# A change to a kernel

A Trainium2 kernel in Tile for eight cores. Each change is traced through the code before it is run; then its result is given, and at the end why.

## The inputs

From the reference program:

~~~python
kernel_name = 'mk_flamingo_gated_d1_seqx_r2_9a1a53'
~~~

The reference program's inputs, by name, type and shape, before any split over the cores:

~~~text
x: bfloat16 [8, 512, 512]
ctx_1024: bfloat16 [8, 512, 512]
g_xattn: bfloat16 [1]
g_ffn: bfloat16 [1]
L0_xattn_w_sim: bfloat16 [1536]
L0_xattn_b_sim: bfloat16 [1]
L0_xattn_W_qv: bfloat16 [2048, 512]
L0_xattn_b_qv: bfloat16 [512]
L0_ffn_Wq: bfloat16 [512, 512]
L0_ffn_Wk: bfloat16 [512, 512]
L0_ffn_Ws: bfloat16 [512, 40]
L0_ffn_Wd: bfloat16 [512, 40]
L0_ffn_Wv: bfloat16 [5, 512, 64]
L0_ffn_Wo: bfloat16 [5, 64, 512]
~~~

## The kernel

This version passes the check below.

~~~python
import concourse.bass as bass
import concourse.tile as tile
from concourse import mybir
from concourse.libnrt import get_dma_mask_from_physical, logical_to_physical_core_id, PhysicalAddress
from concourse.masks import make_identity
BF = mybir.dt.bfloat16
F32 = mybir.dt.float32
ALU = mybir.AluOpType
ACTF = mybir.ActivationFunctionType
AX = mybir.AxisListType
ENG = mybir.EngineType
NT, D, H, E_, DH = 4, 512, 8, 5, 64
SHIFT = 35.0
def input_shard_spec():
    b = ("core_a", "core_b", "hbm")
    return {"x": (b, None, None), "ctx_1024": (b, None, None)}
def kernel(tc, ins, outs):
    nc = tc.nc
    out = outs[0]
    x, ctx = ins["x"], ins["ctx_1024"]
    with (
        tc.sbuf_pool(name="const", bufs=1) as cp,
        tc.sbuf_pool(name="work", bufs=2) as wp,
        tc.sbuf_pool(name="stat", bufs=4) as sp,
        tc.psum_pool(name="pst", bufs=2) as pst,
        tc.psum_pool(name="psa", bufs=2) as psa,
    ):
        x_sb = cp.tile([128, NT, D], BF, name="x_sb")
        c_sb = cp.tile([128, NT, D], BF, name="c_sb")
        x_v = x[0].rearrange("(p n) d -> p n d", n=NT)
        c_v = ctx[0].rearrange("(p n) d -> p n d", n=NT)
        wrow = cp.tile([12, 128], BF, name="wrow")
        bq = cp.tile([1, D], BF, name="bq")
        gg = cp.tile([128, 2], BF, name="gg")
        for t, v in ((x_sb, x_v), (c_sb, c_v)):
            for n in range(0, NT, 2):
                nc.sync.dma_start(t[:, n], v[:, n])
                nc.scalar.dma_start(t[:, n + 1], v[:, n + 1])
        nc.sync.dma_start(wrow[:], ins["L0_xattn_w_sim"].rearrange("(c p) -> c p", p=128))
        nc.sync.dma_start(gg[:, 0:1], ins["g_xattn"].rearrange("(o d) -> o d", o=1).broadcast_to([128, 1]))
        wqv = cp.tile([128, 4, NT, D], BF, name="wqv")
        wqv_src = ins["L0_xattn_W_qv"].rearrange("(a c p) d -> a p c d", a=4, p=128)
        nc.sync.dma_start(wqv[:, 0], wqv_src[0])
        nc.sync.dma_start(bq[:], ins["L0_xattn_b_qv"].rearrange("(o d) -> o d", o=1))
        nc.sync.dma_start(gg[:, 1:2], ins["g_ffn"].rearrange("(o d) -> o d", o=1).broadcast_to([128, 1]))
        for a in (3, 1, 2):
            nc.sync.dma_start(wqv[:, a], wqv_src[a])
        wv = cp.tile([128, NT, 400], BF, name="wv")
        for c in range(NT):
            nc.sync.dma_start(
                wv[:, c, 0:320].rearrange("p (e k) -> p e k", e=E_),
                ins["L0_ffn_Wv"][:, c * 128 : (c + 1) * 128, :].rearrange("e p k -> p e k"),
            )
        nc.sync.dma_start(wv[:, :, 320:360], ins["L0_ffn_Ws"].rearrange("(c p) g -> p c g", p=128))
        nc.sync.dma_start(wv[:, :, 360:400], ins["L0_ffn_Wd"].rearrange("(c p) g -> p c g", p=128))
        wqk = cp.tile([128, 2, NT, D], BF, name="wqk")
        nc.sync.dma_start(wqk[:, 0], ins["L0_ffn_Wq"].rearrange("(c p) d -> p c d", p=128))
        nc.sync.dma_start(wqk[:, 1], ins["L0_ffn_Wk"].rearrange("(c p) d -> p c d", p=128))
        wo = cp.tile([128, 3, D], BF, name="wo")
        wo_src = ins["L0_ffn_Wo"].rearrange("e k d -> (e k) d")
        nc.sync.dma_start(wo[:, 0:2, :], wo_src[0:256].rearrange("(c p) d -> p c d", p=128))
        nc.sync.dma_start(wo[0:64, 2, :], wo_src[256:320])
        warm = cp.tile([128, D], BF, name="warm")
        idf = cp.tile([128, 128], F32, name="idf")
        ident = cp.tile([128, 128], BF, name="ident")
        ones_r = cp.tile([1, 128], F32, name="ones_r")
        ones_b = cp.tile([128, 128], BF, name="ones_b")
        v_sb = cp.tile([128, NT, H, 65], BF, name="v_sb")
        mhalf = cp.tile([128, 1], F32, name="mhalf")
        nshift = cp.tile([128, 1], F32, name="nshift")
        dummy = cp.tile([128, 1], F32, name="dummy")
        wcol = cp.tile([128, 12], F32, name="wcol")
        w1b = cp.tile([128, 4], BF, name="w1b")
        e_sb = cp.tile([128, NT, D], BF, name="e_sb")
        eT = cp.tile([128, NT, D], BF, name="eT")
        cT = cp.tile([128, NT, D], BF, name="cT")
        epT = cp.tile([128, NT, D], BF, name="epT")
        tg = cp.tile([128, 2], F32, name="tg")
        tbq = cp.tile([1, D], BF, name="tbq")
        w1s = cp.tile([128, NT, D], BF, name="w1s")
        w4s = cp.tile([128, NT, D], BF, name="w4s")
        w14 = w4s
        nm = cp.tile([128, NT], F32, name="nm")
        pT = cp.tile([128, NT, NT, 128], BF, name="pT")
        hqT = cT
        ehT = epT
        x2 = cp.tile([128, NT, D], F32, name="x2")
        xnT = cp.tile([128, NT, 4, 128], BF, name="xnT")
        qk = cp.tile([128, NT, 2, 4, 128], BF, name="qk")
        mask_o = cp.tile([128, NT, H, E_, 2], BF, name="mask_o")
        fin = cp.tile([128, NT, D], BF, name="fin")
        stage = cp.tile([128, 7, NT, D], BF, name="stage")
        pTx = cp.tile([128, NT, NT, H, 128], BF, name="pTx")
        def sl(it):
            return slice(it * 128, (it + 1) * 128)
        with tc.manual_schedule(engines={ENG.PE, ENG.Activation, ENG.DVE, ENG.Pool}):
            nc.vector.memset(warm[:], 0)
            make_identity(nc, idf[:])
            nc.vector.memset(mhalf[:], -0.5)
            nc.vector.memset(nshift[:], -SHIFT)
            nc.scalar.activation(dummy[:], mhalf[:], ACTF.Exp)
            nc.vector.memset(ones_r[:], 1.0)
            nc.vector.memset(ones_b[:], 1.0)
            nc.vector.memset(v_sb[:, :, :, 64:65], 1.0)
            nc.vector.tensor_copy(ident[:], idf[:])
            def warmup(n):
                for _ in range(n):
                    nc.tensor.matmul(wm[:], warm[:, 0:128], warm[:])
            wm = psa.tile([128, D], F32, name="wm", tag="a")
            warmup(9)
            def bn(src):
                st = sp.tile([128, 6], F32, name="st")
                nc.vector.bn_stats(st[:], src)
                return st
            def rstd(mv, n):
                rs = sp.tile([128, n], F32, name="rs")
                nc.gpsimd.tensor_scalar(rs[:], mv[:, :, 1], 1e-5, None, ALU.add)
                nc.gpsimd.tensor_tensor(rs[:], rs[:], mhalf[:, 0:1].to_broadcast([128, n]), ALU.pow)
                return rs
            def aggr(st):
                mv = sp.tile([128, 1, 2], F32, name="mv")
                nc.vector.bn_aggr(mv[:, 0], st[:])
                return mv[:, 0], rstd(mv, 1)
            def apply(it, mv, rs):
                n = it % 2
                nc.vector.tensor_scalar(
                    e_sb[:, it, :], x_sb[:, it, :], mv[:, n, 0:1], rs[:, n : n + 1], ALU.subtract, ALU.mult
                )
            mva = sp.tile([128, 2, 2], F32, name="mva")
            mvb = sp.tile([128, 2, 2], F32, name="mvb")
            b0 = bn(x_sb[:, 0, :])
            b1 = bn(x_sb[:, 1, :])
            nc.vector.bn_aggr(mva[:, 0], b0[:])
            b2 = bn(x_sb[:, 2, :])
            nc.vector.bn_aggr(mva[:, 1], b1[:])
            rsa = rstd(mva, 2)
            b3 = bn(x_sb[:, 3, :])
            nc.vector.bn_aggr(mvb[:, 0], b2[:])
            nc.vector.bn_aggr(mvb[:, 1], b3[:])
            rsb = rstd(mvb, 2)
            apply(0, mva, rsa)
            apply(1, mva, rsa)
            apply(2, mvb, rsb)
            apply(3, mvb, rsb)
            with tc.psum_pool(name="psE", bufs=4) as psE:
                wm = psE.tile([128, D], F32, name="wm2", tag="s")
                for it in range(NT):
                    tag, pool = ("t", pst) if it < 2 else ("a", psa)
                    pt = pool.tile([128, 4, 128], BF, name="ptc", tag=tag)
                    for c in range(4):
                        nc.tensor.transpose(pt[:, c, :], c_sb[:, it, c * 128 : (c + 1) * 128], ident[:])
                    nc.scalar.copy(cT[:, :, sl(it)], pt[:])
                    warmup(1)
                warmup(2)
                wps = psE.tile([128, 12], BF, name="wps", tag="s")
                nc.tensor.transpose(wps[:], wrow[:], ident[0:12, 0:12])
                nc.scalar.copy(wcol[:], wps[:])
                nc.scalar.copy(w1b[:], wps[:, 0:4])
                nc.scalar.activation(tg[:, 0:1], gg[:, 0:1], ACTF.Tanh)
                sims = []
                def sim_tile(it, cs):
                    if cs[0] == 0:
                        st_ = psE.tile([128, D], F32, name="sim", tag="s")
                        sims.append(st_)
                    for c in cs:
                        nc.tensor.matmul(sims[it][:], epT[:, c, sl(it)], cT[:, c, :], start=c == 0, stop=c == NT - 1)
                pts = []
                for c in range(NT):
                    tag, pool = ("t", pst) if c < 2 else ("a", psa)
                    pt = pool.tile([128, NT, 128], BF, name="pte", tag=tag)
                    pts.append(pt)
                    for it in range(NT):
                        nc.tensor.transpose(pt[:, it, :], e_sb[:, it, c * 128 : (c + 1) * 128], ident[:])
                    if c % 2 == 0:
                        nc.vector.tensor_scalar(
                            epT[:, c, :], pt[:], wcol[:, 8 + c : 9 + c], wcol[:, 4 + c : 5 + c], ALU.mult, ALU.add
                        )
                    else:
                        nc.scalar.activation(
                            epT[:, c, :], pt[:], ACTF.Identity, scale=wcol[:, 8 + c : 9 + c], bias=wcol[:, 4 + c : 5 + c]
                        )
                for it in range(NT):
                    sim_tile(it, (0,))
                for it in range(NT):
                    sim_tile(it, (1, 2, 3))
                for c in range(2):
                    nc.vector.tensor_copy(eT[:, c, :], pts[c][:])
                    nc.scalar.copy(eT[:, 2 + c, :], pts[2 + c][:])
                for c in range(NT):
                    nc.gpsimd.tensor_scalar(w1s[:, c, :], wqv[:, 0, c, :], tg[:, 0:1], None, ALU.mult)
                nc.gpsimd.tensor_scalar(tbq[:], bq[:], tg[0:1, 0:1], None, ALU.mult)
                e1 = psa.tile([128, NT], F32, name="e1", tag="a")
                for it in range(NT):
                    for c in range(NT):
                        nc.tensor.matmul(
                            e1[:, it : it + 1], eT[:, c, sl(it)], w1b[:, c : c + 1], start=c == 0, stop=c == NT - 1
                        )
                wm = psa.tile([128, D], F32, name="wm", tag="a")
                ps, ss, rcs, dgs = {}, {}, {}, {}
                def mx(it):
                    nc.vector.tensor_reduce(nm[:, it : it + 1], sims[it][:], AX.X, ALU.max, negate=True)
                def ex(it):
                    ps[it] = wp.tile([128, D], BF, name="p", bufs=4)
                    ss[it] = sp.tile([128, 1], F32, name="s")
                    nc.scalar.activation(ps[it][:], sims[it][:], ACTF.Exp, bias=nm[:, it : it + 1], accum_out=ss[it][:])
                def rc(it):
                    rcs[it] = sp.tile([128, 1], F32, name="r")
                    nc.vector.reciprocal(rcs[it][:], ss[it][:])
                def dg(it):
                    dgs[it] = wp.tile([128, 128], BF, name="dg")
                    nc.vector.tensor_scalar(dgs[it][:], ident[:], rcs[it][:], None, ALU.mult)
                def ptr(it):
                    tag, pool = ("t", pst) if it < 2 else ("s", psE)
                    pt = pool.tile([128, 4, 128], F32, name="ptp", tag=tag)
                    for c in range(4):
                        nc.tensor.matmul(pt[:, c, :], ps[it][:, c * 128 : (c + 1) * 128], dgs[it][:])
                    return pt
                for it in range(3):
                    mx(it)
                    ex(it)
                rc(0)
                dg(0)
                mx(3)
                ex(3)
                pt0 = ptr(0)
                warmup(1)
                nc.scalar.copy(pT[:, 0], pt0[:])
                rc(1)
                rc(2)
                dg(1)
                pt1 = ptr(1)
                dg(2)
                pt2 = ptr(2)
                z = cp.tile([128, NT], F32, name="z")
                nc.vector.tensor_tensor(z[:], e1[:], nm[:], ALU.subtract)
                rc(3)
                zm = cp.tile([128, 1], F32, name="zm")
                nc.vector.tensor_reduce(zm[:], z[:], AX.X, ALU.max)
                dg(3)
                zr = psa.tile([1, 128], F32, name="zr", tag="a")
                nc.tensor.matmul(zr[:], zm[:], idf[:])
                nc.vector.tensor_copy(pT[:, 1], pt1[:])
                pt3 = ptr(3)
                nc.scalar.copy(pT[:, 2], pt2[:])
                zx = cp.tile([1, 1], F32, name="zx")
                nc.vector.tensor_reduce(zx[:], zr[:], AX.X, ALU.max, negate=True)
                zb = psa.tile([128, 1], F32, name="zb", tag="a")
                nc.tensor.matmul(zb[:], ones_r[:], zx[:])
                nc.vector.tensor_copy(pT[:, 3], pt3[:])
                nz = cp.tile([128, 1], F32, name="nz")
                nc.vector.tensor_copy(nz[:], zb[:])
                u = cp.tile([128, NT], BF, name="u")
                nc.scalar.activation(u[:], z[:], ACTF.Exp, bias=nz[:])
                def hq_mm(dc, hf):
                    hs = slice(hf * 256, hf * 256 + 256)
                    hq = psE.tile([128, 2, 128], F32, name="hq", tag="s")
                    for jt in range(NT):
                        nc.tensor.matmul(
                            hq[:], c_sb[:, jt, dc * 128 : (dc + 1) * 128], pT[:, 2 * hf : 2 * hf + 2, jt, :],
                            start=jt == 0, stop=jt == NT - 1,
                        )
                    nc.scalar.activation(
                        hqT[:, dc, hs], hq[:].rearrange("p a b -> p (a b)"), ACTF.Identity, scale=tg[:, 0:1]
                    )
                def eh(dc, hf):
                    hs = slice(hf * 256, hf * 256 + 256)
                    nc.vector.tensor_tensor(ehT[:, dc, hs], eT[:, dc, hs], hqT[:, dc, hs], ALU.mult)
                hq_mm(0, 0)
                hq_mm(1, 0)
                hb = psa.tile([128, 5], F32, name="hb", tag="a")
                for it in range(NT):
                    nc.tensor.matmul(hb[:, 4:5], ones_b[:], u[:, it : it + 1], start=it == 0, stop=it == NT - 1)
                for dc in range(NT):
                    for it in range(NT):
                        nc.tensor.matmul(
                            hb[:, dc : dc + 1], e_sb[:, it, dc * 128 : (dc + 1) * 128], u[:, it : it + 1],
                            start=it == 0, stop=it == NT - 1,
                        )
                rt = cp.tile([128, 1], F32, name="rt")
                nc.vector.reciprocal(rt[:], hb[:, 4:5])
                hcb = cp.tile([128, NT], F32, name="hcb")
                nc.vector.tensor_scalar(hcb[:], hb[:, 0:4], rt[:], tg[:, 0:1], ALU.mult, ALU.mult)
                hq_mm(2, 0)
                eh(0, 0)
                eh(1, 0)
                hq_mm(3, 0)
                for c in (2, 3, 0, 1):
                    nc.vector.tensor_scalar(w4s[:, c, :], wqv[:, 3, c, :], hcb[:, c : c + 1], None, ALU.mult)
                    if c >= 2:
                        nc.gpsimd.tensor_tensor(w14[:, c, :], w4s[:, c, :], w1s[:, c, :], ALU.add)
                eh(2, 0)
                eh(3, 0)
                for c in (0, 1):
                    nc.vector.tensor_tensor(w14[:, c, :], w4s[:, c, :], w1s[:, c, :], ALU.add)
                for dc in range(NT):
                    hq_mm(dc, 1)
                    eh(dc, 1)
                nc.scalar.activation(tg[:, 1:2], gg[:, 1:2], ACTF.Tanh)
            with tc.psum_pool(name="pss", bufs=2) as pss:
                hcqs, xns, ths, xvs, gls = {}, {}, {}, {}, {}
                def hcq_mm(it, parts=(0, 1, 2)):
                    for gi in parts:
                        src, w = ((hqT, wqv[:, 1]), (ehT, wqv[:, 2]), (eT, w14))[gi]
                        if gi == 0:
                            hcqs[it] = psa.tile([128, D], F32, name="hcq", tag="a")
                            nc.tensor.matmul(hcqs[it][:], ident[:], x_sb[:, it, :], start=True, stop=False)
                            nc.tensor.matmul(hcqs[it][:], ones_b[0:1, :], tbq[:], start=False, stop=False)
                        for c in range(NT):
                            nc.tensor.matmul(
                                hcqs[it][:], src[:, c, sl(it)], w[:, c, :], start=False, stop=gi == 2 and c == NT - 1
                            )
                lns = {}
                def ln2a(it):
                    mv, rs = aggr(bn(hcqs[it][:]))
                    nb = sp.tile([128, 1], F32, name="nb")
                    nc.vector.tensor_scalar(nb[:], mv[:, 0:1], -1.0, None, ALU.mult)
                    nc.gpsimd.tensor_tensor(nb[:], nb[:], rs[:], ALU.mult)
                    lns[it] = nb, rs
                def ln2b(it):
                    nb, rs = lns[it]
                    xns[it] = xn = wp.tile([128, D], BF, name="xn")
                    nc.scalar.activation(xn[:], hcqs[it][:], ACTF.Identity, bias=nb[:], scale=rs[:])
                def x2c(it):
                    nc.vector.tensor_copy(x2[:, it, :], hcqs[it][:])
                def xn_tr(it):
                    pt = pst.tile([128, 4, 128], BF, name="ptx", tag="t")
                    for c in range(4):
                        nc.tensor.transpose(pt[:, c, :], xns[it][:, c * 128 : (c + 1) * 128], ident[:])
                    nc.scalar.copy(xnT[:, it], pt[:])
                grp = {0: (0, 0, 2), 1: (0, 1, 2), 2: (2, 0, 1), 3: (3, 0, 1)}
                def xv_mm(it):
                    g, n, ng = grp[it]
                    if n == 0:
                        gls[g] = (
                            wp.tile([128, ng, 16, E_], F32, name="gl", tag=f"gl{ng}"),
                            wp.tile([128, ng, 8, E_], F32, name="th", tag=f"th{ng}"),
                        )
                    gl, th = gls[g]
                    pv = pst.tile([128, 400], F32, name="pv", tag="t")
                    for c in range(NT):
                        nc.tensor.matmul(pv[:], xnT[:, it, c, :], wv[:, c, :], start=c == 0, stop=c == NT - 1)
                    xvs[it] = xv = wp.tile([128, 320], BF, name="xv")
                    nc.scalar.copy(xv[:], pv[:, 0:320])
                    nc.scalar.activation(
                        th[:, n], pv[:, 320:360].rearrange("p (g e) -> p g e", e=E_), ACTF.Tanh, scale=0.5
                    )
                    nc.vector.tensor_copy(gl[:, n], pv[:, 320:400].rearrange("p (g e) -> p g e", e=E_))
                wves = {}
                def gates(g):
                    gl, th = gls[g]
                    ng = grp[g][2]
                    m1 = wp.tile([128, ng, 16], F32, name="m1", tag=f"m1{ng}")
                    nc.vector.tensor_reduce(m1[:], gl[:], AX.X, ALU.max)
                    nc.vector.tensor_scalar(th[:], th[:], 0.5, 0.5, ALU.mult, ALU.add)
                    eq = wp.tile([128, ng, 16, E_], F32, name="eq", tag=f"eq{ng}")
                    nc.vector.tensor_tensor(
                        eq[:], gl[:], m1[:].unsqueeze(3).to_broadcast([128, ng, 16, E_]), ALU.is_ge
                    )
                    nc.vector.scalar_tensor_tensor(eq[:], eq[:], -1e30, gl[:], ALU.mult, ALU.add)
                    m2 = wp.tile([128, ng, 16], F32, name="m2", tag=f"m2{ng}")
                    nc.vector.tensor_reduce(m2[:], eq[:], AX.X, ALU.max)
                    mk = wp.tile([128, ng, 8, E_], F32, name="mk", tag=f"mk{ng}")
                    nc.vector.tensor_tensor(
                        mk[:], gl[:, :, 0:8, :], m2[:, :, 0:8].unsqueeze(3).to_broadcast([128, ng, 8, E_]), ALU.is_ge
                    )
                    nc.vector.tensor_tensor(mk[:], mk[:], th[:], ALU.mult)
                    for n in range(ng):
                        nc.vector.tensor_tensor(
                            mask_o[:, g + n],
                            gl[:, n, 8:16, :].unsqueeze(3).to_broadcast([128, 8, E_, 2]),
                            m2[:, n, 8:16].unsqueeze(2).unsqueeze(3).to_broadcast([128, 8, E_, 2]),
                            ALU.is_ge,
                        )
                    wves[g] = wve = wp.tile([128, 8 * ng, E_, 2], BF, name="wve", tag=f"wve{ng}")
                    nc.vector.tensor_copy(
                        wve[:],
                        mk[:].rearrange("p t h e -> p (t h) e").unsqueeze(3).to_broadcast([128, 8 * ng, E_, 2]),
                    )
                def vmul(it):
                    xv, wve = xvs[it], wves[grp[it][0]]
                    h0 = grp[it][1] * 8
                    pr = wp.tile([128, E_, 8, DH], BF, name="pr")
                    for e in (4, 0, 1, 2, 3):
                        (nc.gpsimd if e == 4 else nc.vector).tensor_tensor(
                            pr[:, e].rearrange("p h (a b) -> p h a b", b=2),
                            xv[:, e * 64 : (e + 1) * 64].rearrange("p (a b) -> p a b", b=2).unsqueeze(1).to_broadcast([128, 8, 32, 2]),
                            wve[:, h0 : h0 + 8, e, :].unsqueeze(2).to_broadcast([128, 8, 32, 2]),
                            ALU.mult,
                        )
                    nc.vector.tensor_tensor(pr[:, 0:2], pr[:, 0:2], pr[:, 2:4], ALU.add)
                    nc.vector.tensor_tensor(pr[:, 0], pr[:, 0], pr[:, 1], ALU.add)
                    (nc.vector if it == 3 else nc.gpsimd).tensor_tensor(
                        v_sb[:, it, :, 0:64], pr[:, 0], pr[:, 4], ALU.add
                    )
                def qk_mm(it, a, eng):
                    pq = pst.tile([128, 4, 128], F32, name="pq", tag="t")
                    for hp in range(4):
                        for c in range(NT):
                            nc.tensor.matmul(
                                pq[:, hp, :], wqk[:, a, c, hp * 128 : (hp + 1) * 128], xnT[:, it, c, :],
                                start=c == 0, stop=c == NT - 1,
                            )
                    if eng is nc.scalar:
                        nc.scalar.copy(qk[:, it, a], pq[:])
                    else:
                        eng.tensor_copy(qk[:, it, a], pq[:])
                pTv = pTx[:].rearrange("p i j (hp par) n -> p i j par hp n", par=2)
                def score(it, jt):
                    sc = pss.tile([128, 2, 4, 128], F32, name="sc", tag="sc")
                    for hp in range(4):
                        for par in range(2):
                            ps_ = slice(par * 64, par * 64 + 64)
                            nc.tensor.matmul(sc[:, par, hp, :], qk[ps_, jt, 1, hp, :], qk[ps_, it, 0, hp, :])
                    nc.scalar.activation(pTv[:, it, jt], sc[:], ACTF.Exp, bias=nshift[:], scale=0.125)
                ats, cts = {}, {}
                def pvmul(it, a):
                    if a == 0:
                        ats[it] = (
                            wp.tile([128, H, DH], BF, name="an"),
                            wp.tile([128, H, E_, 2], BF, name="mo"),
                            wp.tile([128, H, E_, DH], BF, name="po"),
                        )
                    an, mo, po = ats[it]
                    h0 = 4 * a
                    av = psa.tile([128, 4, 65], F32, name="av", tag="a")
                    for h in range(4):
                        for jt in range(NT):
                            nc.tensor.matmul(
                                av[:, h, :], pTx[:, it, jt, h0 + h, :], v_sb[:, jt, h0 + h, :],
                                start=jt == 0, stop=jt == NT - 1,
                            )
                    rs = sp.tile([128, 4, 1], F32, name="rs2")
                    nc.vector.reciprocal(rs[:], av[:, :, 64:65])
                    nc.scalar.copy(an[:, h0 : h0 + 4, :], av[:, :, 0:64])
                    nc.gpsimd.tensor_tensor(
                        mo[:, h0 : h0 + 4], mask_o[:, it, h0 : h0 + 4],
                        rs[:].unsqueeze(2).to_broadcast([128, 4, E_, 2]), ALU.mult,
                    )
                def pomul(it, a):
                    an, mo, po = ats[it]
                    h0 = 4 * a
                    for e in (4, 0, 1, 2, 3):
                        (nc.gpsimd if e == 4 else nc.vector).tensor_tensor(
                            po[:, h0 : h0 + 4, e, :].rearrange("p h (a b) -> p h a b", b=2),
                            an[:, h0 : h0 + 4, :].rearrange("p h (a b) -> p h a b", b=2),
                            mo[:, h0 : h0 + 4, e, :].unsqueeze(2).to_broadcast([128, 4, 32, 2]),
                            ALU.mult,
                        )
                    if it < 3:
                        for eng, es in ((nc.gpsimd, slice(4, 5)), (nc.vector, slice(0, 4))):
                            eng.tensor_tensor(
                                po[:, h0 : h0 + 2, es], po[:, h0 : h0 + 2, es], po[:, h0 + 2 : h0 + 4, es], ALU.add
                            )
                def outA(it):
                    an, mo, po = ats[it]
                    pf = po[:].rearrange("p h e k -> p h (e k)")
                    hl = list(range(8)) if it == 3 else [0, 1, 4, 5]
                    pt = pst.tile([128, 3, 128], F32, name="pct", tag="t")
                    ct = wp.tile([128, 3, 128], BF, name="ct")
                    for ch in range(3):
                        w = 64 if ch == 2 else 128
                        for n, h in enumerate(hl):
                            nc.tensor.matmul(
                                pt[0:w, ch, :], pf[:, h, ch * 128 : ch * 128 + w], ident[:],
                                start=n == 0, stop=n == len(hl) - 1,
                            )
                    nc.scalar.copy(ct[:, 0:2, :], pt[:, 0:2, :])
                    nc.scalar.copy(ct[0:64, 2, :], pt[0:64, 2, :])
                    cts[it] = ct
                def outB(it):
                    ct = cts[it]
                    nh = 2 if it == 3 else 1
                    w = D // nh
                    for n in range(nh):
                        cs = slice(n * w, (n + 1) * w)
                        fo = pst.tile([128, w], F32, name="fo", tag="t")
                        nc.tensor.matmul(fo[:], ct[:, 0, :], wo[:, 0, cs], start=True, stop=False)
                        nc.tensor.matmul(fo[:], ct[:, 1, :], wo[:, 1, cs], start=False, stop=False)
                        nc.tensor.matmul(fo[:], ct[0:64, 2, :], wo[0:64, 2, cs], start=False, stop=True)
                        nc.vector.scalar_tensor_tensor(
                            fin[:, it, cs], fo[:], tg[:, 1:2], x2[:, it, cs], ALU.mult, ALU.add
                        )
                A, V = nc.scalar, nc.vector
                hcq_mm(0)
                ln2a(0)
                x2c(0)
                ln2b(0)
                hcq_mm(1)
                ln2a(1)
                x2c(1)
                xn_tr(0)
                ln2b(1)
                hcq_mm(2)
                ln2a(2)
                x2c(2)
                xn_tr(1)
                xv_mm(0)
                xv_mm(1)
                gates(0)
                qk_mm(0, 0, A)
                ln2b(2)
                qk_mm(0, 1, A)
                vmul(0)
                qk_mm(1, 0, A)
                qk_mm(1, 1, A)
                xn_tr(2)
                score(0, 0)
                score(0, 1)
                hcq_mm(3, (0,))
                vmul(1)
                score(1, 0)
                hcq_mm(3, (1,))
                score(1, 1)
                hcq_mm(3, (2,))
                ln2a(3)
                xv_mm(2)
                gates(2)
                x2c(3)
                qk_mm(2, 0, A)
                ln2b(3)
                qk_mm(2, 1, A)
                vmul(2)
                xn_tr(3)
                score(2, 0)
                xv_mm(3)
                gates(3)
                score(0, 2)
                qk_mm(3, 0, A)
                vmul(3)
                score(1, 2)
                qk_mm(3, 1, A)
                score(0, 3)
                score(1, 3)
                score(2, 1)
                pvmul(0, 0)
                pvmul(0, 1)
                pomul(0, 0)
                pomul(0, 1)
                score(2, 2)
                pvmul(1, 0)
                pvmul(1, 1)
                score(2, 3)
                pomul(1, 0)
                outA(0)
                pomul(1, 1)
                score(3, 0)
                outB(0)
                pvmul(2, 0)
                pvmul(2, 1)
                score(3, 1)
                outA(1)
                pomul(2, 0)
                score(3, 2)
                outB(1)
                pomul(2, 1)
                score(3, 3)
                outA(2)
                pvmul(3, 0)
                pvmul(3, 1)
                outB(2)
                pomul(3, 0)
                pomul(3, 1)
                outA(3)
                outB(3)
        pieces = [(0, 0, D), (1, 0, D), (2, 0, D), (3, 0, 256), (3, 256, D)]
        with tc.collective(replica_groups=[list(range(8))], shared_outs=[stage[:]], sems=len(pieces)) as cc:
            o_v = out.rearrange("r (p n) d -> p r n d", n=NT)
            for n, (it, c0, c1) in enumerate(pieces):
                for arm in tc.SwitchCoreId([ENG.Pool, ENG.SP], n=256):
                    r = arm.logical % 8
                    base = arm.logical - r
                    dst = PhysicalAddress.from_phys(
                        logical_to_physical_core_id(base, arm.node_id_4), node_id=arm.node_id_4
                    )
                    if r:
                        cc.remote_dma(
                            stage[:, r - 1, it, c0:c1], fin[:, it, c0:c1], remote_sem=cc.sems[n], pid=dst.pnc,
                            routing_id=dst.rid, dma_engine_mask=get_dma_mask_from_physical(arm.pa.phys, dst.phys),
                        )
                    else:
                        tot = 0
                        for k in range(1, 8):
                            ph = logical_to_physical_core_id(base + k, arm.node_id_4)
                            tot += bin(get_dma_mask_from_physical(ph, dst.phys)).count("1")
                        if n == 0:
                            cc.wait_entry_barrier(synchronizes=[stage[:]])
                        cc.wait_inc(cc.sems[n], tot, acquire=[stage[:, :, it, c0:c1]])
                        nc.sync.dma_start(o_v[:, 0, it, c0:c1], fin[:, it, c0:c1])
                        nc.sync.dma_start(o_v[:, 1:8, it, c0:c1], stage[:, :, it, c0:c1])
~~~

## The check

Each version is built for the chip and then run in the instruction-level simulator with its race detector on. The run must end, and the outputs must be finite and agree with the reference within bounds. A version can fail by a data race, a semaphore race, a deadlock, NaN or inf, wrong values, a read of memory that it has not written, or a refusal by the build. The simulator fills memory that was never written with NaN and refuses most reads of bytes that still belong to an earlier tile. Tile gives a tile its slot at its first write; tiles of one tag take their slots in the order in which the code first writes them, while other ready work may be reordered; a deadlock over slots is found when the kernel is built.

## Change 1, to the kernel above

~~~diff
--- before.py
+++ after.py
@@ -11,6 +11,8 @@
 ENG = mybir.EngineType
 NT, D, H, E_, DH = 4, 512, 8, 5, 64
 SHIFT = 35.0
+R_LO, R_HI = 4e-31, 1e26
+N_OK = 32 * 128
 def input_shard_spec():
     b = ("core_a", "core_b", "hbm")
     return {"x": (b, None, None), "ctx_1024": (b, None, None)}
@@ -90,6 +92,8 @@
         mask_o = cp.tile([128, NT, H, E_, 2], BF, name="mask_o")
         fin = cp.tile([128, NT, D], BF, name="fin")
         stage = cp.tile([128, 7, NT, D], BF, name="stage")
+        rsall = cp.tile([128, NT, H], F32, name="rsall")
+        flag = cp.tile([1, 2], mybir.dt.int32, name="flag")
         pTx = cp.tile([128, NT, NT, H, 128], BF, name="pTx")
         def sl(it):
             return slice(it * 128, (it + 1) * 128)
@@ -413,7 +417,7 @@
                             nc.tensor.matmul(sc[:, par, hp, :], qk[ps_, jt, 1, hp, :], qk[ps_, it, 0, hp, :])
                     nc.scalar.activation(pTv[:, it, jt], sc[:], ACTF.Exp, bias=nshift[:], scale=0.125)
                 ats, cts = {}, {}
-                def pvmul(it, a):
+                def pvmul(it, a, gp=nc.gpsimd):
                     if a == 0:
                         ats[it] = (
                             wp.tile([128, H, DH], BF, name="an"),
@@ -429,25 +433,25 @@
                                 av[:, h, :], pTx[:, it, jt, h0 + h, :], v_sb[:, jt, h0 + h, :],
                                 start=jt == 0, stop=jt == NT - 1,
                             )
-                    rs = sp.tile([128, 4, 1], F32, name="rs2")
-                    nc.vector.reciprocal(rs[:], av[:, :, 64:65])
+                    rs = rsall[:, it, h0 : h0 + 4].unsqueeze(2)
+                    nc.vector.reciprocal(rs, av[:, :, 64:65])
                     nc.scalar.copy(an[:, h0 : h0 + 4, :], av[:, :, 0:64])
-                    nc.gpsimd.tensor_tensor(
+                    gp.tensor_tensor(
                         mo[:, h0 : h0 + 4], mask_o[:, it, h0 : h0 + 4],
-                        rs[:].unsqueeze(2).to_broadcast([128, 4, E_, 2]), ALU.mult,
-                    )
-                def pomul(it, a):
+                        rs.unsqueeze(2).to_broadcast([128, 4, E_, 2]), ALU.mult,
+                    )
+                def pomul(it, a, gp=nc.gpsimd):
                     an, mo, po = ats[it]
                     h0 = 4 * a
                     for e in (4, 0, 1, 2, 3):
-                        (nc.gpsimd if e == 4 else nc.vector).tensor_tensor(
+                        (gp if e == 4 else nc.vector).tensor_tensor(
                             po[:, h0 : h0 + 4, e, :].rearrange("p h (a b) -> p h a b", b=2),
                             an[:, h0 : h0 + 4, :].rearrange("p h (a b) -> p h a b", b=2),
                             mo[:, h0 : h0 + 4, e, :].unsqueeze(2).to_broadcast([128, 4, 32, 2]),
                             ALU.mult,
                         )
                     if it < 3:
-                        for eng, es in ((nc.gpsimd, slice(4, 5)), (nc.vector, slice(0, 4))):
+                        for eng, es in ((gp, slice(4, 5)), (nc.vector, slice(0, 4))):
                             eng.tensor_tensor(
                                 po[:, h0 : h0 + 2, es], po[:, h0 : h0 + 2, es], po[:, h0 + 2 : h0 + 4, es], ALU.add
                             )
@@ -480,7 +484,70 @@
                         nc.vector.scalar_tensor_tensor(
                             fin[:, it, cs], fo[:], tg[:, 1:2], x2[:, it, cs], ALU.mult, ALU.add
                         )
-                A, V = nc.scalar, nc.vector
+                def check(pr_):
+                    okt = sp.tile([128, 2, 2 * H], BF, name="okt")
+                    rv = rsall[:, 2 * pr_ : 2 * pr_ + 2, :].rearrange("p t h -> p (t h)")
+                    nc.gpsimd.tensor_scalar(okt[:, 0], rv, R_LO, None, ALU.is_gt)
+                    nc.gpsimd.tensor_scalar(okt[:, 1], rv, R_HI, None, ALU.is_lt)
+                    cnt = pst.tile([1, 4 * H], F32, name="cnt", tag="t")
+                    nc.tensor.matmul(cnt[:], ones_b[:, 0:1], okt[:].rearrange("p a b -> p (a b)"))
+                    with nc.allow_low_precision("exact small integer count"):
+                        nc.vector.tensor_reduce(flag[:, pr_ : pr_ + 1], cnt[:], AX.X, ALU.add)
+                def exact(it):
+                    for h in range(H):
+                        hp, ps_ = h // 2, slice((h % 2) * 64, (h % 2) * 64 + 64)
+                        sn = pst.tile([128, NT, 128], F32, name="sn", tag="t")
+                        nc.tensor.matmul(sn[:], qk[ps_, it, 0, hp, :], qk[ps_, :, 1, hp, :])
+                        snv = sn[:].rearrange("p a b -> p (a b)")
+                        nmx = sp.tile([128, 1], F32, name="nmx")
+                        nc.vector.tensor_reduce(nmx[:], snv, AX.X, ALU.max, negate=True)
+                        nc.vector.tensor_scalar(nmx[:], nmx[:], 0.125, None, ALU.mult)
+                        p = wp.tile([128, D], BF, name="p", bufs=4)
+                        nc.scalar.activation(p[:], snv, ACTF.Exp, bias=nmx[:], scale=0.125)
+                        pt = pst.tile([128, 4, 128], BF, name="ptf", tag="t")
+                        for c in range(4):
+                            nc.tensor.transpose(pt[:, c, :], p[:, c * 128 : (c + 1) * 128], ident[:])
+                        nc.scalar.copy(pTx[:, it, :, h, :], pt[:])
+                    for a_ in range(2):
+                        pvmul(it, a_, nc.vector)
+                        pomul(it, a_, nc.vector)
+                    outA(it)
+                    outB(it)
+                def guard(pr_):
+                    n_ok = nc.values_load(
+                        flag[0:1, pr_ : pr_ + 1], engines=[ENG.PE, ENG.Activation, ENG.DVE], min_val=0, max_val=4096 * H
+                    )
+                    with tc.If(n_ok < N_OK, preferred_fallthrough_block=False):
+                        exact(2 * pr_)
+                        exact(2 * pr_ + 1)
+                def send(n):
+                    it, c0, c1 = pieces[n]
+                    for arm in tc.SwitchCoreId([ENG.Pool, ENG.SP], n=256):
+                        r = arm.logical % 8
+                        base = arm.logical - r
+                        dst = PhysicalAddress.from_phys(
+                            logical_to_physical_core_id(base, arm.node_id_4), node_id=arm.node_id_4
+                        )
+                        if r:
+                            cc.remote_dma(
+                                stage[:, r - 1, it, c0:c1], fin[:, it, c0:c1], remote_sem=cc.sems[n], pid=dst.pnc,
+                                routing_id=dst.rid, dma_engine_mask=get_dma_mask_from_physical(arm.pa.phys, dst.phys),
+                            )
+                        else:
+                            tot = 0
+                            for k in range(1, 8):
+                                ph = logical_to_physical_core_id(base + k, arm.node_id_4)
+                                tot += bin(get_dma_mask_from_physical(ph, dst.phys)).count("1")
+                            if n == 0:
+                                cc.wait_entry_barrier(synchronizes=[stage[:]])
+                            cc.wait_inc(cc.sems[n], tot, acquire=[stage[:, :, it, c0:c1]])
+                            nc.sync.dma_start(o_v[:, 0, it, c0:c1], fin[:, it, c0:c1])
+                            nc.sync.dma_start(o_v[:, 1:8, it, c0:c1], stage[:, :, it, c0:c1])
+                pieces = [(0, 0, D), (1, 0, D), (2, 0, D), (3, 0, 256), (3, 256, D)]
+                o_v = out.rearrange("r (p n) d -> p r n d", n=NT)
+                A = nc.scalar
+                cch = tc.collective(replica_groups=[list(range(8))], shared_outs=[stage[:]], sems=len(pieces))
+                cc = cch.__enter__()
                 hcq_mm(0)
                 ln2a(0)
                 x2c(0)
@@ -515,9 +582,9 @@
                 ln2a(3)
                 xv_mm(2)
                 gates(2)
-                x2c(3)
                 qk_mm(2, 0, A)
                 ln2b(3)
+                x2c(3)
                 qk_mm(2, 1, A)
                 vmul(2)
                 xn_tr(3)
@@ -534,56 +601,41 @@
                 score(2, 1)
                 pvmul(0, 0)
                 pvmul(0, 1)
+                score(2, 2)
                 pomul(0, 0)
                 pomul(0, 1)
-                score(2, 2)
                 pvmul(1, 0)
                 pvmul(1, 1)
+                check(0)
                 score(2, 3)
                 pomul(1, 0)
+                score(3, 0)
                 outA(0)
                 pomul(1, 1)
-                score(3, 0)
+                score(3, 1)
                 outB(0)
                 pvmul(2, 0)
                 pvmul(2, 1)
-                score(3, 1)
                 outA(1)
                 pomul(2, 0)
                 score(3, 2)
                 outB(1)
+                guard(0)
+                send(0)
+                send(1)
                 pomul(2, 1)
                 score(3, 3)
-                outA(2)
                 pvmul(3, 0)
                 pvmul(3, 1)
+                check(1)
+                outA(2)
                 outB(2)
                 pomul(3, 0)
                 pomul(3, 1)
                 outA(3)
                 outB(3)
-        pieces = [(0, 0, D), (1, 0, D), (2, 0, D), (3, 0, 256), (3, 256, D)]
-        with tc.collective(replica_groups=[list(range(8))], shared_outs=[stage[:]], sems=len(pieces)) as cc:
-            o_v = out.rearrange("r (p n) d -> p r n d", n=NT)
-            for n, (it, c0, c1) in enumerate(pieces):
-                for arm in tc.SwitchCoreId([ENG.Pool, ENG.SP], n=256):
-                    r = arm.logical % 8
-                    base = arm.logical - r
-                    dst = PhysicalAddress.from_phys(
-                        logical_to_physical_core_id(base, arm.node_id_4), node_id=arm.node_id_4
-                    )
-                    if r:
-                        cc.remote_dma(
-                            stage[:, r - 1, it, c0:c1], fin[:, it, c0:c1], remote_sem=cc.sems[n], pid=dst.pnc,
-                            routing_id=dst.rid, dma_engine_mask=get_dma_mask_from_physical(arm.pa.phys, dst.phys),
-                        )
-                    else:
-                        tot = 0
-                        for k in range(1, 8):
-                            ph = logical_to_physical_core_id(base + k, arm.node_id_4)
-                            tot += bin(get_dma_mask_from_physical(ph, dst.phys)).count("1")
-                        if n == 0:
-                            cc.wait_entry_barrier(synchronizes=[stage[:]])
-                        cc.wait_inc(cc.sems[n], tot, acquire=[stage[:, :, it, c0:c1]])
-                        nc.sync.dma_start(o_v[:, 0, it, c0:c1], fin[:, it, c0:c1])
-                        nc.sync.dma_start(o_v[:, 1:8, it, c0:c1], stage[:, :, it, c0:c1])
+                guard(1)
+                send(2)
+                send(3)
+                send(4)
+                cch.__exit__(None, None, None)
~~~

### Trace

1. Hunks in order.
 - Constants `R_LO, R_HI = 4e-31, 1e26` and `N_OK = 32 * 128` = 4096.
 - New const tiles `rsall` [128,4,8] F32 (128 bytes) and `flag` [1,2] int32.
 - `pvmul`/`pomul` gain `gp`; tile `rs2` becomes a slice of `rsall`.
 - New `check`, `exact`, `guard`, `send`. They use tags "t" and "a" (PSUM), `p`, `an`, `mo`, `po`, `ct`, and new `okt`, `nmx`. `V` is dropped; the collective is entered by hand before `hcq_mm(0)`.
 - `x2c(3)` moves behind `ln2b(3)`.
 - The tail is reordered: scores earlier, `check(0)`, `guard(0)`, `send(0)`, `send(1)` in mid-stream, `outA(2)` after `pvmul(3,1)`. The old collective block is removed and replaced by `send`.

2. Names. Is `V` still read? Every `qk_mm` call passes `A`, and no other line names `V`. `pieces`, `o_v` and `cc` are set before the first `send(0)`; the closures read them at call time. `gp=nc.gpsimd` is bound at definition. All names resolve.

3. `rs` shape. `rsall[:, it, h0 : h0 + 4].unsqueeze(2)` is [128,4,1], matching `av[:, :, 64:65]`. `rs.unsqueeze(2)` is [128,4,1,1] and broadcasts to [128,4,5,2], as the tile form did. Writers cover `it` 0..3 with h0 = 0 and 4, so eight columns per `it`. `check(0)` reads `it` 0 and 1 after `pvmul(1, 1)`; `check(1)` reads 2 and 3 after `pvmul(3, 1)`. Every byte has a writer first.

4. Count. `okt` is [128,2,16]; both halves are written by GpSimd from SBUF to SBUF, with no PSUM operand. `cnt` [1,32] is `ones_b[:, 0:1]` (K=128, M=1) against 32 columns; each column is 128 if all hold. The reduction gives 32·128 = 4096 = `N_OK`, so `n_ok < N_OK` is false when all are in range. The maximum 4096 lies under `max_val` 32768. The sum is exact in F32, and the int32 output sits inside `allow_low_precision`. On a chip a NaN or inf reciprocal would fail a comparison and take the branch. For moderate scores the denominator is near 512·e^-35, about 3e-13, so r is near 3e12, inside both limits. The drawn inputs are not printed, so which way the branch goes cannot be proved; the branch must also be right.

5. Body of `exact`. `sn` [128,4,128] F32 is 2 KiB, one bank. lhsT is `qk[ps_, it, 0, hp, :]` (64 x 128), rhs `qk[ps_, :, 1, hp, :]` (64 x 4 x 128): rows are queries, columns keys. For h=0: hp 0, partitions 0–63; h=5: hp 2, partitions 64–127; h=7: hp 3, 64–127. This agrees with `(hp par)` in `pTv`. `nmx` is -max, then times 0.125, which suits `scale=0.125`. The transposes put keys on partitions, and `pTx[:, it, :, h, :]` takes [key, jt, query], the layout `pvmul` reads. `ptf` is BF like its input. All `qk` and `v_sb` for the four tiles are written before `guard(0)`. The math holds.

6. Does `exact` need an engine outside `[ENG.PE, ENG.Activation, ENG.DVE]`? `pvmul(it, a_, nc.vector)` and `pomul(it, a_, nc.vector)` move the GpSimd work to DVE; `outA` and `outB` use PE, ACT and DVE only. Nothing remains on Pool. Each of the three loads its own register from `flag`, whose writer is the DVE reduction in `check`; Tile orders that read.

7. Row tiles: even and odd heads in `exact` use K rows 0–63 and 64–127, and the Trainium skill's PSUM page warns of two row tiles writing one bank at once. Each `sn` is a separate tile; a slot is reused only after its reader, the exp, is done, so two row tiles never share a live bank. Closed by the "t" slot release.

8. Slots of `an`, `mo`, `po` (2 each). ats0, ats1 fill both; ats2 is first written after `outA(0)`, taking ats0's slot. At `guard(0)`, ats2 is still live: `pomul(2, 1)` and `outA(2)` come later. `exact(0)` takes the slot ats1 left after `outA(1)`. Can `exact(1)` get one? A strict rotation would hand it ats2's slot and block, since its release lies past the If. Slots come from a free pool, so it takes the one `exact(0)` frees when its own `outA` ends, still inside the If. Then `pvmul(3, 0)`, now ahead of `outA(2)`, takes the same slot while ats2 holds the other. Two suffice throughout. `guard(1)` runs after `outA(3)`, with both free.

9. Other slots. `p` has four, all of whose early users are done. `ct`: cts1 is read by `outB(1)` before the guard. In "t", per head `sn` then `ptf`, each with a reader before the next reuse; `cnt` is drained by DVE before `outB`. PSUM banks: pst 2, psa 2, pss 2 x 2 = 4, total 8; no new tag is added.

10. Engine queue cycles. At `check(0)`, PE waits for Pool's `okt`; Pool before it has `pomul(0,*)` and `mo` of tile 1, which need ACT's `an` and DVE's reciprocals of PE work already issued. Nothing there waits for a PE instruction after `cnt`. At `check(1)`, Pool has `send(0)` and `send(1)` in front. On core 0 those may wait for other cores. The other cores' sends depend on their own `fin` tiles 0 and 1 and on entering the collective, and not on core 0's later Pool work. No cycle.

11. Reordered tail. Are all scores before their `pvmul`? score(1,3) precedes pvmul(1,0); score(2,3) precedes pvmul(2,0); score(3,0..3) precede pvmul(3,0). `x2c(3)` still reads `hcqs[3]` before `pvmul(0,0)` wants an "a" slot. Yes throughout.

12. `send`. It is the removed loop body verbatim, with `n` 0..4, own `cc.sems[n]`, same `tot`, and the entry barrier at n == 0. `fin[:, 0]` and `fin[:, 1]` are final after `guard(0)`; `fin[:, 2]`, `fin[:, 3]` after `guard(1)`. Later `outB(2)` writes another region than the one in flight. Each wait keeps one semaphore per piece, so no increments mix. How the builder treats an open collective round an If is not printed.

13. Space. Const tiles sum to about 163,904 bytes, work to 39,808, stat to about 1,300: near 205,000 of about 208 KiB. The new tiles add 128 + 32 + 4·64 + 4·32, under 600 bytes. It fits.

14. Weighing. No certain fault was found. The riskiest new access is `exact(1)` writing `an`/`po` while ats2 is live; the free-pool slot that `exact(0)` releases after `outA(it)` closes it. What remains is the builder's handling of the If inside the manual schedule with an open collective. The forecast is a pass.

Verdict before the run: it passes the check (chance of passing: 74 in 100).

### Result

The version deadlocked.

~~~text
concourse.bass_interp.DeadlockException: Deadlock detected!
Tile an_1380 (needed by I-1275, BassTileConditionalBlock from kernel.py::520) is waiting for a slot of tag 'an' (without tag= or offset=, a tile's tag is its name) of pool 'work' (bufs=2); only 1 of that tag's slots is held (by an_1182), but this control-flow block can't start until as many are free as its body uses.
If the tiles on a line above must be live at the same time, raise bufs= for their tag or give some of them another tag.
Core 0, ins I-1640, BassTileSwitchBlock from kernel.py::525 deadlocked waiting for instruction I-1457, InstTensorScalarPtr from kernel.py::484 to complete in instruction I-1640
Core 0, ins I-1993, BassTileSwitchBlock from kernel.py::525 deadlocked waiting for instruction I-1905, InstEventSemaphore from kernel.py::542 to complete in instruction I-1993
Core 0, ins I-1993, BassTileSwitchBlock from kernel.py::525 deadlocked waiting for instruction I-1927, InstEventSemaphore from kernel.py::542 to complete in instruction I-1993
Core 0, ins I-1
~~~

## Trying a fix

The message says that the conditional block I-1275, `with tc.If(n_ok < N_OK, ...)` at line 520, cannot start: `an_1380` needs a slot, `bufs=2`, one is held by `an_1182`, and this block wants all the `an` slots its body uses free beforehand. The body calls `exact` twice, each allocating an `an` in `pvmul(it, 0)`, so it asks for two. `an_1182` is likely tile 2's: the change put `guard(0)` after `pvmul(2, 0)` but before `pomul(2, 1)`, its last use. The switch blocks of the other lines, on core 0, are `send`s stuck behind it. `mo` and `po` share the slip. A repair can bring two free slots of each tag. Starting tile 2 after `guard(0)` does so without added space; `outB(1)` has then released `ct` too. `guard(1)` follows `outB(3)` and needs nothing.

~~~diff
--- before.py
+++ after.py
@@ -615,8 +615,5 @@
                 score(3, 1)
                 outB(0)
-                pvmul(2, 0)
-                pvmul(2, 1)
                 outA(1)
-                pomul(2, 0)
                 score(3, 2)
                 outB(1)
@@ -624,4 +621,7 @@
                 send(0)
                 send(1)
+                pvmul(2, 0)
+                pvmul(2, 1)
+                pomul(2, 0)
                 pomul(2, 1)
                 score(3, 3)
~~~

At `guard(0)` tiles 0 and 1 have finished `outA` and `outB`, so both slots of `an`, `mo`, `po` and `ct` are free. Tile 2 then takes one and tile 3 the other. No byte is added, and `score(2, 3)` still precedes `pvmul(2, 0)`. The new order puts tile 2's Pool work behind two sends, which wait for no later work of core 0. The main risk is a second fault that this deadlock hid, around the conditional inside the open collective. Chance of passing: 77 in 100.

The patched version passed the check.

The run confirms the repair for the check; the patched version was not run on a chip. The move cures the fault: tile 2 takes its slots only after the block. It gives up issuing tile 2's attention-value work, and its first `pomul`, ahead of `guard(0)`. The run does not isolate `mo` and `po`, or show whether `exact` was executed. That the `send` blocks were stuck behind the conditional is likely, not stated by the message.

## Why change 1 failed

The message itself gives the rule for a tag whose tiles the body is the first to write, here `an`: a control-flow block starts only when as many slots of the tag are free as its body uses, so a slot whose last reader stands behind the block in the manual order can never be freed for it. Before the change there was no `tc.If`. Each tile asked for its slot alone, at its first write, and two slots were enough.

On a chip. The build stops while the instructions are being ordered, so no program exists and nothing reaches a chip.

The trace in hindsight. Step 8 reached the place and closed it wrongly: "Slots come from a free pool, so it takes the one `exact(0)` frees when its own `outA` ends, still inside the If." That grants slots tile by tile inside the block, where the block needs them at its start. The printed order was enough for a warning: two `an` tiles in the body, `bufs=2`, and `guard(0)` between `pvmul(2, 0)` and `pomul(2, 1)`. "Two suffice throughout" is false for that order; in the order of the patched version two do suffice. Step 14 repeated the false closure as the riskiest access.

Step 9's clearance of `p` and `ct` stands, since their earlier readers all come before the guard, but it did not ask for the block's whole need at entry. Step 10 also let Pool on core 0 wait at the sends, which `cc.wait_inc` does not cause: by default it holds no engine, and this core's later reads and writes of the acquired part of `stage`, here the `nc.sync` stores out of it, wait for the count. What `cc.wait_entry_barrier` holds is not shown. Its "No cycle" looked at engine queues only.

To carry over. When a `tc.If` body allocates from tags shared with surrounding manually ordered code, count the slots the body uses against those free at its entry, and look for a holder whose last reader stands after the block.
